# A change to a kernel

A Trainium2 kernel in Tile. Each change is traced through the code before it is run; then its result is given, and at the end why.

## The inputs

The reference program's inputs, by name, type and shape:

~~~text
x: float32 [2, 512, 1024]
ctx_4096: float32 [2, 1024, 1024]
g_xattn: float32 [1]
g_ffn: float32 [1]
L0_xattn_x1_scale: float32 [1]
L0_xattn_x1_zp: float32 [1]
L0_xattn_x2_scale: float32 [1]
L0_xattn_x2_zp: float32 [1]
L0_ffn_router_w: float32 [1024, 16]
L0_ffn_router_b: float32 [16]
L0_ffn_router_bias: float32 [16]
L0_ffn_ew1: float32 [16, 1024, 256]
L0_ffn_eb1: float32 [16, 256]
L0_ffn_ew2: float32 [16, 1024, 256]
L0_ffn_eb2: float32 [16, 256]
L0_ffn_ew3: float32 [16, 256, 1024]
L0_ffn_eb3: float32 [16, 1024]
L0_ffn_sw1: float32 [1024, 512]
L0_ffn_sb1: float32 [512]
L0_ffn_sw2: float32 [1024, 512]
L0_ffn_sb2: float32 [512]
L0_ffn_sw3: float32 [512, 1024]
L0_ffn_sb3: float32 [1024]
~~~

## The kernel

This version passes the check below. Parts that the changes do not touch are left out, as marked.

~~~python
from contextlib import ExitStack
import concourse.bass as bass
import concourse.tile as tile
from concourse import mybir
from concourse.bass import ds, ts
from concourse.masks import make_identity
from concourse._compat import with_exitstack
F32 = mybir.dt.float32
F32R = mybir.dt.float32r
BF16 = mybir.dt.bfloat16
U8 = mybir.dt.uint8
I32 = mybir.dt.int32
AF = mybir.ActivationFunctionType
ALU = mybir.AluOpType
AX = mybir.AxisListType
P = 128
D = 1024
KD = D // P
B = 2
S = 512
TB = S // P
NT = B * TB
E = 16
QC = 32
NQ = P // QC
G = 4
INTER = 256
EC = INTER // P
SC = 2 * INTER // P
NC = SC + 2 * EC
KH = KD // 2
EPS = 1e-5
PAD = 128
NSLAB = 17
NW2K = 7
LOWEST = -3.4028234663852886e38
LOADS = "x.1 x.3 c.0 c.1 x.2 c.2 c.3 c.4 c.5 c.6 c.7.0 c.7.1 w.1.1 x.4 b w.1.0 w.0.1 x.5 w.0.0"
START = """
# ... lines 39 to 75 left out
):
# ... lines 77 to 79 left out
    wide = ctx.enter_context(tc.tile_pool(name="wide", bufs=1))
    octs = ctx.enter_context(tc.tile_pool(name="octs", bufs=14))
    slabs = ctx.enter_context(tc.tile_pool(name="slabs", bufs=NSLAB))
    const = ctx.enter_context(tc.tile_pool(name="const", bufs=1))
    small = ctx.enter_context(tc.tile_pool(name="small", bufs=3))
    route = ctx.enter_context(tc.tile_pool(name="route", bufs=1))
    ps_mm = ctx.enter_context(tc.tile_pool(name="ps_mm", bufs=6, space=bass.MemoryType.PSUM))
    ps_tr = ctx.enter_context(tc.tile_pool(name="ps_tr", bufs=2, space=bass.MemoryType.PSUM))
    spill = ctx.enter_context(tc.tile_pool(name="spill", bufs=1, space=bass.MemoryType.DRAM))
    def slab(name, dtype, shape=(P, D)):
        return slabs.tile(list(shape), dtype, tag="slab", name=name)
    def octo(name, dtype, shape):
        return octs.tile(list(shape), dtype, tag="oct", name=name)
    zero = wide.tile([P, S], BF16, name="zero")
    ones = wide.tile([P, P], F32, name="ones")
    ident_b = wide.tile([P, P], BF16, name="ident_b")
    wide.tile([P, PAD], U8, name="pad")
    def bank(name, dtype=F32, shape=(P, 512)):
        return ps_mm.tile(list(shape), dtype, tag="mm", name=name)
    def tbank(name, dtype=F32, shape=(P, 512)):
        return ps_tr.tile(list(shape), dtype, tag="tr", name=name)
    sc_in = const.tile([P, 6], F32, name="sc_in")
    nc.sync.dma_start(sc_in, scal.partition_broadcast(P))
    X = [None] * NT
    x_after = [spill.tile([P, D], F32, name=f"x_after{t}") for t in range(NT)]
    h_dram = [spill.tile([P, KH, B * S], F32, name=f"h{n}") for n in ("shared", "routed")]
    h_all = [h_dram[c // SC][:, c % SC] for c in range(NC)]
    dq = [nc.sync]
    def load_x(t, parts=1):
        X[t] = slab(f"X{t}", F32)
        for h in range(parts):
            cols = ts(h, D // parts)
            dq[0].dma_start(X[t][:, cols], xf[ts(t, P), cols])
    mhalf = const.tile([P, 1], F32, name="mhalf")
    nc.vector.memset(mhalf, -0.5)
    warm = const.tile([P, 1], F32, name="warm")
    nc.scalar.activation(warm, mhalf, AF.Silu)
    ident = const.tile([P, P], F32, name="ident")
    make_identity(nc, ident)
    nc.scalar.copy(ident_b, ident)
    rs = const.tile([P, 4], F32, name="rs")
    nc.vector.reciprocal(rs, sc_in[:, 0:4])
    rs1, rs2 = rs[:, 0:1], rs[:, 2:3]
    nz = const.tile([P, 4], F32, name="nz")
    nc.vector.tensor_scalar(nz, sc_in[:, 0:4], -1.0, None, ALU.mult)
    z8 = const.tile([P, 4], U8, name="z8")
    nc.vector.tensor_copy(z8, sc_in[:, 0:4])
    zodd = const.tile([P, 4], F32, name="zodd")
    nc.vector.tensor_tensor(zodd, z8, sc_in[:, 0:4], ALU.is_equal)
    z1c, z2c, nz1, nz2 = sc_in[:, 1:2], sc_in[:, 3:4], nz[:, 1:2], nz[:, 3:4]
    def pick(eng):
        return {"act": nc.scalar, "dve": nc.vector, "pool": nc.gpsimd}[eng]
    def copy(eng, out, src):
        if eng == "act":
            nc.scalar.copy(out, src)
        else:
            pick(eng).tensor_copy(out, src)
    def centre(eng, out, q8, nz):
        if eng == "act":
            nc.scalar.activation(out, q8, AF.Identity, bias=nz)
        else:
            pick(eng).tensor_scalar(out, q8, nz, 1.0, ALU.add, ALU.mult)
    H = D // 2
    half = lambda h: ts(h, H)
# ... lines 144 to 147 left out
    def bn(t, h):
        if h == 0:
            st_[t] = small.tile([P, 2, 6], F32, name=f"st{t}", tag="st", bufs=4)
        nc.vector.bn_stats(st_[t][:, h, :], X[t][:, half(h)])
    def ag(t):
        mv_[t] = small.tile([P, 2], F32, name=f"mv{t}", tag="mv", bufs=4)
        nc.vector.bn_aggr(mv_[t], st_[t])
    def qa(t, eng):
        rb = [small.tile([P, 1], F32, name=f"{n}{t}", tag=n, bufs=4) for n in ("r", "qa", "qb")]
        ab_[t] = rb
        pick(eng).tensor_scalar(rb[0], mv_[t][:, 1:2], EPS, None, ALU.add)
    def qp(t):
        r = ab_[t][0]
        nc.gpsimd.tensor_tensor(r, r, mhalf, ALU.pow)
    def qr(t, eng):
        r, a, b = ab_[t]
        pick(eng).tensor_mul(a, r, rs1)
        pick(eng).tensor_scalar(b, mv_[t][:, 0:1], a, z1c, ALU.mult, ALU.subtract)
    def qn(t, eng):
        b = ab_[t][2]
        pick(eng).tensor_scalar(b, b, -1.0, None, ALU.mult)
    def q8(t, eng, h=None):
        if h in (0, None):
            q8_[t] = small.tile([P, D], U8, name=f"q8x{t}", tag="w2k", bufs=NW2K)
        a, b = ab_[t][1:]
        out, src = q8_[t][:, cols(h)], X[t][:, cols(h)]
        if eng == "act":
            nc.scalar.activation(out, src, AF.Identity, bias=b, scale=a)
        else:
            pick(eng).tensor_scalar(out, src, a, b, ALU.mult, ALU.subtract)
    def qc(t, eng, h=None):
        if h in (0, None):
            qx_[t] = small.tile([P, D], BF16, name=f"qx{t}", tag="w2k", bufs=NW2K)
        centre(eng, qx_[t][:, cols(h)], q8_[t][:, cols(h)], nz1)
    def qt(t, h=None):
        if h in (0, None):
            pq_[t] = tbank(f"pq{t}", BF16, (P, KD, P))
        for k in range(KD)[tiles(h)]:
            nc.tensor.transpose(pq_[t][:, k, :], qx_[t][:, ts(k, P)], ident_b)
    def qe(t, eng, h=None):
        copy(eng, qT[t // TB][:, t % TB, tiles(h)], pq_[t][:, tiles(h)])
    c8_, raws, qT, cq, acc = {}, {}, {}, {}, {}
    def c8(b, k, eng, h=None):
        if h in (0, None):
            c8_[b, k] = small.tile([P, D], U8, name=f"q8c{b}_{k}", tag="w2k", bufs=NW2K)
        out, src = c8_[b, k][:, cols(h)], raws[b, k][:, cols(h)]
        if eng == "act":
            nc.scalar.activation(out, src, AF.Identity, bias=z2c, scale=rs2)
        else:
            pick(eng).tensor_scalar(out, src, rs2, z2c, ALU.mult, ALU.add)
    def cc(b, k, eng, h=None):
        centre(eng, cq[b][k // KH][:, k % KH, cols(h)], c8_[b, k][:, cols(h)], nz2)
    def mm(t, k, h=None):
        b = t // TB
        if k == 0:
            acc[t] = [bank(f"at{t}_{h}") for h in range(2)]
        for h in range(2) if h is None else (h,):
            nc.tensor.matmul(
                acc[t][h], qT[b][:, t % TB, k, :], cq[b][k // KH][:, k % KH, half(h)], start=(k == 0), stop=(k == KD - 1)
            )
    sq_, md_, xn_, px_ = {}, {}, {}, {}
    def e(t, h):
        if h == 0:
            sq_[t] = [small.tile([P, 2], F32, name=f"{n}{t}", tag=n, bufs=4) for n in "sq"]
        xs = X[t][:, half(h)]
        nc.vector.scalar_tensor_tensor(
            xs, acc[t][h], cx_scale, xs, ALU.mult, ALU.add, accum_out=sq_[t][0][:, h : h + 1]
        )
    def sq(t, h):
        if h == 0:
            xn_[t] = slab(f"xn{t}", F32)
        s, q = sq_[t]
        nc.scalar.activation(
            xn_[t][:, half(h)], X[t][:, half(h)], AF.Square,
            bias=s[:, h : h + 1], scale=-float(H), accum_out=q[:, h : h + 1],
        )
    def fm(t, eng):
        s, eng = sq_[t][0], pick(eng)
        d = small.tile([P, 1], F32, name=f"d{t}", tag="d", bufs=4)
        eng.tensor_tensor(d, s[:, 0:1], s[:, 1:2], ALU.subtract)
        eng.tensor_scalar(d, d, d, H / 2.0, ALU.mult, ALU.mult)
        nm = small.tile([P, 1], F32, name=f"nm{t}", tag="nm", bufs=4)
        eng.tensor_scalar(nm, s[:, 0:1], s[:, 1:2], -1.0 / D, ALU.add, ALU.mult)
        md_[t] = nm, d
    def fc(t, eng):
        d = md_[t][1]
        pick(eng).tensor_scalar(d, sq_[t][1][:, 0:1], d, EPS * D * H * H, ALU.add, ALU.add)
    def fa(t, eng):
        d = md_[t][1]
        pick(eng).tensor_scalar(d, sq_[t][1][:, 1:2], d, 1.0 / (D * H * H), ALU.add, ALU.mult)
    def fr(t):
        d = md_[t][1]
        nc.gpsimd.tensor_tensor(d, d, mhalf, ALU.pow)
    def fn(t, h):
        nm, r = md_[t]
        nc.vector.tensor_scalar(xn_[t][:, half(h)], X[t][:, half(h)], nm, r, ALU.add, ALU.mult)
    def px(t, q, where="t"):
        px_[t, q] = (bank if where == "m" else tbank)(f"px{t}_{q}", F32, (P, 4, P))
        for k in range(4):
            nc.tensor.transpose(px_[t, q][:, k, :], xn_[t][:, ts(4 * q + k, P)], ident)
    def part(t):
        return slice(None), slice(None), ts(t % TB, P)
    def xh(t, q, eng):
        copy(eng, XH[t // TB][q][part(t)], px_[t, q])
    def xl(t, q):
        b, p = t // TB, part(t)
        nc.vector.tensor_tensor(XL[b][q][p], px_[t, q], XH[b][q][p].bitcast(F32), ALU.subtract)
    def xc(t, q):
        if not xs[1]:
            xs[1].extend(slab(f"xf1_{i}", F32, (P, 2, S)) for i in range(4))
        for i in range(2):
            nc.scalar.mul(xs[1][2 * q + i][:, :, ts(t % TB, P)], px_[t, q][:, ts(i, 2)], -1.0)
    def xd(t):
        nc.sync.dma_start(x_after[t], X[t])
    def ud(c, lo):
        nc.sync.dma_start(h_all[c][:, lo : lo + 256], sa_[c, lo])
    def split(raw, hi, lo):
        nc.scalar.copy(hi, raw)
        nc.vector.tensor_tensor(lo, raw, hi.bitcast(F32), ALU.subtract)
        return hi, lo
    def split_in_two(name, raw):
        return split(raw, *(slab(f"{name}{n}", F32R, tuple(raw.shape)) for n in "hl"))
    def split_in_one(name, raw):
        both = octo(name, F32R, (P, 2, *raw.shape[1:]))
        return split(raw, both[:, 0], both[:, 1])
    def load_up(name, w1, w2, c):
        raws = []
        for n, w in (("a", w1), ("b", w2)):
            raw = slab(f"{name}{n}{c}r", F32, (P, KD, P))
            dq[0].dma_start(raw, w(c))
            raws.append(raw)
        return raws
# ... lines 280 to 295 left out
    def temp(name, n=S):
        return small.tile([P, S], F32, name=name, tag="w2k", bufs=NW2K)[:, :n]
    def up_post(name, acc, b1, b2, n=S):
        sa = temp(name, n)
        nc.scalar.activation(sa, acc[0], AF.Silu, bias=b1)
        nc.vector.scalar_tensor_tensor(sa, acc[1], b2, sa, ALU.add, ALU.mult)
        return sa
    def prep_pair(name, wa, wb, W):
# ... lines 304 to 315 left out
        for n, t in (("32", wb), ("14", wa)):
            h, l = split_in_two(f"{name}t{n}", t)
            W[f"T{n[0]}"], W[f"T{n[1]}"] = (h[:, lo], l[:, lo]), (h[:, hi], l[:, hi])
            yield
    def half_product(p, a, w, first):
        (xh, xl), (wh, wl) = A[a], w
        for x, w, f, l in ((xh, wh, first, False), (xl, wh, False, False), (xh, wl, False, True)):
            for k in range(KH):
                nc.tensor.matmul(
                    p, w[:, k, :], x[:, k, :], start=f and k == 0, stop=l and k == KH - 1,
                    skip_group_check=not first,
                )
    W = {n: {} for n in range(NC)}
    firsts = {}
    def first_product(n):
        pa, pb, pc = firsts[n] = [bank(f"b{n}{i}") for i in "ABC"]
        half_product(pa, "A11", W[n]["B11"], True)
        return lambda: nc.scalar.copy(pb, pa)
    def pair(n, b1, b2, gates=None, between=(), keep=()):
        pa, pb, pc = firsts[n]
        between = iter(between)
        def product(p, a, w, first=False):
            half_product(p, a, W[n][w], first)
            meanwhile()
        def meanwhile():
            for step in next(between, ()):
                step()
        def gated(silu, b):
            if gates is not None:
                nc.gpsimd.tensor_tensor(silu, silu, gates[:, ts(b, S)], ALU.mult)
        def done(h, silu, b):
            got = keep[0] if keep and b == 0 else h
            nc.vector.tensor_tensor(got, h, silu, ALU.mult)
            nc.sync.dma_start(h_all[n][:, ts(b, S)], got)
        s1, s6, s7, s11 = (temp(f"b{n}{i}") for i in ("s1", "s6", "s7", "s11"))
        product(pb, "S2", "T2")
        nc.scalar.activation(s6, pb, AF.Identity, bias=b2)
        product(pa, "A12", "B21")
        nc.scalar.activation(s11, pa, AF.Silu, bias=b1)
        gated(s11, 0)
        product(pb, "S3", "T3")
        nc.scalar.activation(s7, pb, AF.Identity, bias=b2)
        product(pc, "S1", "T1", True)
        nc.vector.tensor_tensor(s7, pc, s7, ALU.add)
        product(pb, "A22", "T4")
        nc.scalar.activation(s1, pb, AF.Silu, bias=b1)
        gated(s1, 1)
        done(s7, s1, 1)
        if n + 1 < NC:
            copy_first = first_product(n + 1)
            meanwhile()
            copy_first()
        else:
            meanwhile()
        product(pc, "S4", "B22")
        nc.vector.tensor_tensor(s6, pc, s6, ALU.add)
        done(s6, s11, 0)
    def new_x(name):
        return [octo(f"{name}{q}", F32R, (P, KH, S)) for q in range(2)]
    XH, XL = [None] * B, [None] * B
    sw1c = lambda c: sw1[:, ts(c, P)].rearrange("(k p) n -> p k n", p=P)
    sw2c = lambda c: sw2[:, ts(c, P)].rearrange("(k p) n -> p k n", p=P)
    def load_w(c, i):
        wr.setdefault(c, {})[i] = slab(f"s{'ab'[i]}{c}r", F32, (P, KD, P))
        nc.sync.dma_start(wr[c][i], (sw1c, sw2c)[i](c))
    def load_c(b, k, h=None):
        if h in (0, None):
            if b == 0 or k < 6:
                if k % 2 == 0:
                    raws[b] = octo(f"cr{b}_{k}", F32, (P, 2, D))
                raws[b, k] = raws[b][:, k % 2]
            else:
                raws[b, k] = slab(f"cr{b}_{k}", F32)
        nc.sync.dma_start(raws[b, k][:, cols(h)], cx[b, ts(k, P), cols(h)])
    wsh = {}
    wr = {}
    NB = 2 * SC + 2 * E * EC
    br = const.tile([NB, P], F32, name="br")
    load_x(0, 2)
    for load in LOADS.split():
        kind, *at = load.split(".")
        at = [int(a) for a in at]
        if kind == "x":
            load_x(*at)
        elif kind == "c":
            load_c(0, *at)
        elif kind == "w":
            load_w(*at)
        else:
            nc.sync.dma_start(br, hbias)
    tg = const.tile([P, 2], F32, name="tg")
    nc.scalar.activation(tg, sc_in[:, 4:6], AF.Tanh)
    cx_scale = const.tile([P, 1], F32, name="cx_scale")
    nc.vector.tensor_mul(cx_scale, sc_in[:, 0:1], sc_in[:, 2:3])
    nc.vector.tensor_mul(cx_scale, cx_scale, tg[:, 0:1])
    tgf = tg[:, 1:2]
    bT = const.tile([P, NB], F32, name="bT")
    sb1c = lambda c: bT[:, c : c + 1]
    sb2c = lambda c: bT[:, SC + c : SC + c + 1]
    def sup_mm(c, b, lo=0, n=S, i=(0, 1), then=None):
        return up_mm("s", c, b, wsh[c], lo, n, i, then)
    def sup_post(c, b, got, lo=0, n=S):
        h = up_post(f"sa{c}_{b}_{lo}", got, sb1c(c), sb2c(c), n)
        nc.sync.dma_start(h_all[c][:, b * S + lo : b * S + lo + n], h)
    nc.vector.memset(zero, 0.0)
    pz, pb_, up_, sa_ = [], [], {}, {}
    def kb(n):
        if not pz:
            pz.append(bank("pz"))
        for _ in range(n):
            nc.tensor.matmul(pz[0], zero[:, :P], zero, start=True, stop=True)
    def pb():
        pb_.append(tbank("pbt", F32, (P, NB)))
        nc.tensor.transpose(pb_[0], br, ident[:NB, :NB])
    def bt():
        nc.scalar.copy(bT, pb_[0])
    def wh(c, i, h, eng):
        if h == 0:
            both = octo(f"s{'ab'[i]}{c}", F32R, (P, 2, KD, P))
            wsh.setdefault(c, [None, None])[i] = both[:, 0], both[:, 1]
        copy(eng, wsh[c][i][0][:, ts(h, 4)], wr[c][i][:, ts(h, 4)])
    def wl(c, i, h, eng):
        (hi, lo), k = wsh[c][i], ts(h, 4)
        pick(eng).tensor_tensor(lo[:, k], wr[c][i][:, k], hi[:, k].bitcast(F32), ALU.subtract)
    def um(c, lo, i, p):
        if p == 0:
            up_[c, lo, i] = bank(f"sp{c}_{lo}_{i}")[:, :256]
        hi, lo_ = wsh[c][i]
        w, x = ((hi, XH), (hi, XL), (lo_, XH))[p]
        for k in range(KD):
            nc.tensor.matmul(
                up_[c, lo, i], w[:, k, :], x[0][k // KH][:, k % KH, lo : lo + 256],
                start=p == 0 and k == 0, stop=p == 2 and k == KD - 1,
            )
    def us(c, lo):
        sa_[c, lo] = temp(f"sa{c}_{lo}", 256)
        nc.scalar.activation(sa_[c, lo], up_[c, lo, 0], AF.Silu, bias=sb1c(c))
    def ug(c, lo):
        nc.vector.scalar_tensor_tensor(sa_[c, lo], up_[c, lo, 1], sb2c(c), sa_[c, lo], ALU.add, ALU.mult)
    def ld():
        for k in range(KD):
            load_c(1, k)
        load_x(6)
        load_x(7)
    def lw():
        nc.sync.dma_start(rwf[:, :, :E], rw.rearrange("(k p) e -> p k e", p=P))
        nc.sync.dma_start(rb4[:E], rvec[0:E].unsqueeze(1))
        nc.sync.dma_start(rbi, rvec[E : 2 * E].partition_broadcast(P))
    def lv():
        for i in range(2):
            load_w(2, i)
    rwf = const.tile([P, KD, QC], F32, name="rwf")
    rb4 = const.tile([P, 1], F32, name="rb4")
    rbi = const.tile([P, E], F32, name="rbi")
    tie_i = const.tile([P, E], I32, name="tie_i")
    tie = const.tile([P, E], F32, name="tie")
    lowest = const.tile([P, NT * E], F32, name="lowest")
    nc.gpsimd.memset(rb4, 0.0)
    nc.gpsimd.memset(rwf, 0.0)
    def rc():
        nc.gpsimd.memset(ones, 1.0)
        nc.gpsimd.iota(tie_i, pattern=[[-1, E]], base=E, channel_multiplier=0)
        nc.gpsimd.tensor_copy(tie, tie_i)
        nc.gpsimd.memset(lowest, LOWEST)
    def stage(b):
        qT[b] = octo(f"qT{b}", BF16, (P, TB, KD, P))
        cq[b] = [octo(f"cq{b}_{q}", BF16, (P, KH, D)) for q in range(2)]
    def lz():
        raw3.extend(load_up("s", sw1c, sw2c, 3))
    def pw():
        last = small.tile([P, 1], F32, name="last", tag="last", bufs=1)
        for t in (4, 6):
            nc.gpsimd.tensor_copy(last, xn_[t][:, D - 1 : D])
        xs[0].extend(router_x(0, nc.gpsimd))
    def xx(b):
        XH[b], XL[b] = new_x(f"XH{b}"), new_x(f"XL{b}")
# ... lines 492 to 495 left out
    def rt(name, shape=(P, NT, E), dtype=F32):
        full = shape == (P, NT, E)
        return route.tile(list(shape), dtype, name=name, tag="full" if full else name, bufs=8 if full else 1)
    def over(v, n=E):
        return v.unsqueeze(2).to_broadcast([P, NT, n])
    def router_x(b, eng):
        xs = []
        for i in range(4):
            x = slab(f"xf{b}_{i}", F32, (P, 2, S))
            eng.tensor_tensor(
                x, XH[b][i // 2][:, ts(i % 2, 2)].bitcast(F32), XL[b][i // 2][:, ts(i % 2, 2)].bitcast(F32), ALU.add
            )
            xs.append(x)
        return xs
    def router_logits(b, lT, xs, sign=1.0):
        pl = bank(f"pl{b}")
        for k in range(KD):
            q = k % NQ
            nc.tensor.matmul(
                pl[ts(q, QC)], rwf[:, k, :], xs[k // 2][:, k % 2], start=k < NQ, stop=k >= KD - NQ
            )
        lT.append(temp(f"lT{b}"))
        nc.scalar.activation(lT[b], pl, AF.Identity, bias=rb4, scale=sign)
    def router_turn(lT):
        logits = rt("logits")
        for b in range(B):
            plt = tbank(f"plt{b}", F32, (P, TB, NQ, QC))
            for t in range(TB):
                nc.tensor.transpose(plt[:, t], lT[b][:, ts(t, P)], ident)
            nc.vector.tensor_reduce(
                logits[:, ts(b, TB)], plt[:, :, :, :E].rearrange("p t q e -> p t e q"), AX.X, ALU.add
            )
        return logits
    def first_max(name, v, n):
        m = rt(f"{name}m", (P, NT))
        nc.vector.tensor_reduce(m, v, AX.X, ALU.max)
        o = rt(f"{name}o", (P, NT, n))
        nc.vector.tensor_tensor(o, v, over(m, n), ALU.is_equal)
        order = tie[:, E - n :].unsqueeze(1).to_broadcast([P, NT, n])
        nc.vector.tensor_mul(o, o, order)
        nc.vector.tensor_reduce(m, o, AX.X, ALU.max)
        nc.vector.tensor_tensor(o, order, over(m, n), ALU.is_equal)
        return o
    key = route.tile([P, E], F32, name="key")
    gate = route.tile([P, NT, E], F32, name="gate")
    n_chosen = route.tile([P, 1], I32, name="n_chosen")
    def choose(plt):
        mx = rt("mx", (P, NT))
        nc.vector.tensor_reduce(mx, plt, AX.X, ALU.max)
        ex = rt("ex")
        nc.vector.tensor_tensor(ex, plt, over(mx), ALU.subtract)
        nc.scalar.activation(ex, ex, AF.Exp)
        sm = rt("sm", (P, NT))
        nc.vector.tensor_reduce(sm, ex, AX.X, ALU.add)
        nc.vector.reciprocal(sm, sm)
        score = rt("score")
        nc.vector.tensor_mul(score, ex, over(sm))
        nc.vector.tensor_add(score, score, rbi.unsqueeze(1).to_broadcast([P, NT, E]))
        low = lowest.rearrange("p (t e) -> p t e", e=E)
        gm = rt("gm", (P, NT, G))
        nc.vector.tensor_reduce(gm, score.rearrange("p t (g e) -> p t g e", g=G), AX.X, ALU.max)
        go = first_max("g1", gm, G)
        nc.vector.copy_predicated(gm, go.bitcast(I32), low[:, :, :G])
        go2 = first_max("g2", gm, G)
        nc.vector.tensor_add(go, go, go2)
        kept = rt("kept")
        nc.vector.tensor_copy(
            kept.rearrange("p t (g e) -> p t g e", g=G), go.unsqueeze(3).to_broadcast([P, NT, G, E // G])
        )
        masked = rt("masked")
        nc.vector.tensor_copy(masked, low)
        nc.vector.copy_predicated(masked, kept.bitcast(I32), score)
        sel = first_max("e1", masked, E)
        nc.vector.copy_predicated(masked, sel.bitcast(I32), low)
        sel2 = first_max("e2", masked, E)
        nc.vector.tensor_add(sel, sel, sel2)
        nc.vector.tensor_mul(gate, score, sel)
        return sel
    def count(sel):
        pcn = tbank("pcn", F32, (P, NT, E))
        nc.tensor.matmul(pcn, ones, sel, start=True, stop=True)
        cnt = rt("cnt", (P, E))
        nc.vector.tensor_reduce(cnt, pcn.rearrange("p t e -> p e t"), AX.X, ALU.add)
        nc.vector.tensor_scalar(cnt, cnt, 0.0, None, ALU.is_gt)
        nc.vector.tensor_mul(key, cnt, tie)
        n = rt("n", (P, 1))
        nc.vector.tensor_reduce(n, cnt, AX.X, ALU.add)
        nc.vector.tensor_copy(n_chosen, n)
    def next_expert(j):
        m = rt(f"m{j}", (P, 1))
        nc.vector.tensor_reduce(m, key, AX.X, ALU.max)
        ei = rt(f"ei{j}", (P, 1), I32)
        nc.vector.tensor_scalar(ei, m, -1.0, float(E), ALU.mult, ALU.add)
        oh = rt(f"oh{j}", (P, E))
        nc.vector.tensor_scalar(oh, tie, m, None, ALU.is_equal)
        nc.vector.scalar_tensor_tensor(key, key, m, key, ALU.is_lt, ALU.mult)
        gj = rt(f"gj{j}")
        nc.vector.tensor_mul(gj, gate, oh.unsqueeze(1).to_broadcast([P, NT, E]))
        gv = rt(f"gv{j}", (P, NT))
        nc.vector.tensor_reduce(gv, gj, AX.X, ALU.add)
        bs = rt(f"bs{j}", (P, 2, EC, E))
        nc.vector.tensor_mul(
            bs, bT[:, 2 * SC :].rearrange("p (w e c) -> p w c e", w=2, c=EC),
            oh.unsqueeze(1).unsqueeze(1).to_broadcast([P, 2, EC, E]),
        )
        bv = rt(f"bv{j}", (P, 2, EC))
        nc.vector.tensor_reduce(bv, bs, AX.X, ALU.add)
        return dq[0].value_load(ei[0:1, 0:1], min_val=0, max_val=E - 1), gv, bv
    def expert_up(e):
        return [(lambda c, w=w: w[ds(e, 1), :, ts(c, P)].rearrange("o (k p) n -> p (o k) n", p=P)) for w in (ew1, ew2)]
    manual = ctx.enter_context(ExitStack())
    manual.enter_context(tc.manual_schedule())
    for step in START.split():
        name, *args = step.split(".")
        do[name](*(int(a) if a.isdigit() else a for a in args))
    prep = [None]
    def begin(n, raws):
        prep[0] = prep_pair(f"b{n}", *raws, W[n])
        next(prep[0])
    def go():
        next(prep[0], None)
    got = sup_mm(0, 1, i=(0,))
    begin(3, raw3)
    go()
    go()
    go()
    go()
    lT, turned = [], []
    for b in range(B):
        router_logits(b, lT, xs[b], (1.0, -1.0)[b])
    got += sup_mm(0, 1, i=(1,), then=lambda: turned.append(router_turn(lT)))
    sel = choose(turned[0])
    sup_post(0, 1, got)
    got1 = sup_mm(1, 1, i=(0,))
    got1 += sup_mm(1, 1, i=(1,), then=lambda: count(sel))
    chosen = [next_expert(j) for j in range(2)]
    a11, a12, a21, a22 = xs[0][:2], xs[0][2:], xs[1][:2], xs[1][2:]
    s1, s2, s3, s4 = a22, a11, a21, a12
    A = {"A11": (XH[0][0], XL[0][0]), "A12": (XH[0][1], XL[0][1]), "A22": (XH[1][1], XL[1][1])}
    def add_x(out, p):
        for i in range(2):
            nc.gpsimd.dma_start(out[i], p[i], accum_op=ALU.add)
    def split_x(name, src):
        hi, lo = A[name] = [octo(f"{name}{n}", F32R, (P, KH, S)) for n in "hl"]
        for i in range(2):
            split(src[i], hi[:, ts(i, 2)], lo[:, ts(i, 2)])
    add_x(s1, a21)
    add_x(s3, a11)
    add_x(s2, s1)
    add_x(s4, s2)
    split_x("S2", s2)
    sup_post(1, 1, got1)
    split_x("S3", s3)
    got2 = sup_mm(2, 1, i=(0,))
    copy_first = first_product(3)
    nc.tensor.matmul(firsts[3][1], zero[:, :P], zero, start=True, stop=True)
    copy_first()
    got2 += sup_mm(2, 1, i=(1,))
    sup_post(2, 1, got2)
    g_row = [spill.tile([B * S], F32, name=f"g_row{j}") for j in range(2)]
    gates = [None] * 2
    raws_up = {}
    def load_block(n):
        j, c = divmod(n - SC, EC)
        raws_up[n] = load_up(f"e{j}", *expert_up(chosen[j][0]), c)
    def load_gates(j):
        gates[j] = slab(f"gates{j}", F32)
        nc.sync.dma_start(gates[j], g_row[j].partition_broadcast(P))
    load_block(SC)
    for j in range(2):
        nc.sync.dma_start(g_row[j].rearrange("(t p) -> p t", p=P), chosen[j][1])
    def expert_row(w, e, c=None):
        if c is None:
            return w[ds(e, 1), :].rearrange("o d -> (o d)").partition_broadcast(P)
        return w[ds(e, 1), ts(c, P), :].rearrange("o p d -> (o p) d")
    PR = 67
    rowsets = {}
    def load_rows():
        g, e = rowsets["G"], rowsets["E"] = [slab(f"{n}rows", F32) for n in "GE"]
        nc.gpsimd.memset(g, 0.0)
        nc.gpsimd.memset(e, 0.0)
        for q in range(3):
            nc.gpsimd.memset(g[32 * q : 32 * q + 1], 1.0)
        row = lambda v, n: v[n : n + 65 : 32]
        nc.sync.dma_start(row(e, 0), sb3.partition_broadcast(3))
        for j in range(2):
            nc.sync.dma_start(row(g, j + 1), g_row[j].partition_broadcast(3))
            nc.sync.dma_start(row(e, j + 1), eb3[ds(chosen[j][0], 1), :].rearrange("o d -> (o d)").partition_broadcast(3))
    def split_rows(n, low):
        raw = rowsets[n]
        both = rowsets[n] = slab(f"{n}both", F32R)
        cl = half(0) if n == "D" else slice(None)
        nc.scalar.copy(both[:PR, cl], raw[:PR, cl])
        l = slice(low, low + 3)
        nc.vector.tensor_tensor(both[l, cl], raw[l, cl], both[l, cl].bitcast(F32), ALU.subtract)
    def less_rows():
        e = rowsets["E"]
        d = rowsets["D"] = slab("Drows", F32)
        nc.vector.tensor_tensor(d[:PR, half(0)], e[:PR, half(0)], e[:PR, half(1)], ALU.subtract)
    def bias_mm(p, t, h, cl=slice(None), first=False):
        e = rowsets["D"][:PR, half(0)] if h == 2 else rowsets["E"][:PR, half(h)]
        nc.tensor.matmul(
            p, rowsets["G"][:PR, ts(t, P)], e[:, cl], start=first, stop=False, skip_group_check=True
        )
    f = lambda fn, *a, **k: (lambda: fn(*a, **k))
    pair(3, sb1c(3), sb2c(3), None, (
        [f(split_x, "S1", s1)],
        [f(lambda: begin(SC, raws_up[SC]))],
        [f(split_x, "S4", s4)],
        [go],
        [go],
        [go, f(load_block, SC + 1), f(load_gates, 0), load_rows],
        [go],
    ))
    def in_oct(name, dtype=F32):
        b = octo(name, dtype, (P, KH, S))
        return [b[:, 0:2], b[:, 2:4]]
    def in_slabs(name, dtype=F32):
        return [slab(f"{name}{i}", dtype, (P, 2, S)) for i in range(2)]
    def h_part(routed, b, i):
        return h_dram[routed][:, ts(i, 2), ts(b, S)]
    def w3_part(routed, h, i):
        if routed:
            return ew3[ds(chosen[i][0], 1), :, half(h)].rearrange("o (k p) d -> p (o k) d", p=P)
        return sw3[ts(i, 2 * P), half(h)].rearrange("(k p) d -> p k d", p=P)
    R, HI, LO = {}, {}, {}
    def fetch(name, part, *at, buf=in_oct, parts=(0, 1)):
        if parts[0] == 0:
            R[name] = buf(f"r{name}")
        for i in parts:
            nc.sync.dma_start(R[name][i], part(*at, i))
    def add_part(name, part, *at, parts=(0, 1)):
        for i in parts:
            nc.gpsimd.dma_start(R[name][i], part(*at, i), accum_op=ALU.add)
    def high(name, buf=in_oct, parts=(0, 1)):
        if parts[0] == 0:
            HI[name] = buf(f"{name}h", F32R)
        for i in parts:
            nc.scalar.copy(HI[name][i], R[name][i])
    def low(name, buf=in_oct, parts=(0, 1)):
        if parts[0] == 0:
            LO[name] = buf(f"{name}l", F32R)
        for i in parts:
            nc.vector.tensor_tensor(LO[name][i], R[name][i], HI[name][i].bitcast(F32), ALU.subtract)
    def scaled(name, src, by, buf=in_oct):
        R[name] = buf(f"r{name}")
        for i in range(2):
            nc.scalar.mul(R[name][i], R[src][i], by)
    def less(name, p, q, at):
        R[name] = R[at]
        for i in range(2):
            nc.vector.tensor_tensor(R[name][i], R[p][i], R[q][i], ALU.subtract)
    def down_mm(p, t, a, b, first, cl=slice(None)):
        for k in range(KH):
            (ah, al), (bh, bl) = ((m[k // 2][:, k % 2] for m in (HI[n], LO[n])) for n in (a, b))
            for i, (x, w) in enumerate(((ah, bh), (ah, bl), (al, bh))):
                nc.tensor.matmul(
                    p, x[:, ts(t, P)], w[:, cl], start=first and k == 0 and i == 0, stop=k == KH - 1 and i == 2,
                    skip_group_check=not first,
                )
    def down_load(t):
        X[t] = slab(f"Y{t}", F32)
        nc.sync.dma_start(X[t], x_after[t])
    def down_add(p, t, h, store, cl=None):
        cl = half(h) if cl is None else slice(h * H + cl.start, h * H + cl.stop)
        nc.vector.scalar_tensor_tensor(X[t][:, cl], p, tgf, X[t][:, cl], ALU.mult, ALU.add)
        if store:
            nc.sync.dma_start(of[ts(t, P), cl], X[t][:, cl])
    def before_last():
        fetch("A11", h_part, 0, 0, buf=in_slabs)
        fetch("B11", w3_part, 0, 0, buf=in_slabs)
    between = {n: [[] for _ in range(7)] for n in range(SC, NC)}
    for n in range(SC, NC - 1):
        between[n][0].append(f(lambda n=n: begin(n + 1, raws_up[n + 1])))
        for k in (1, 2, 3, 4):
            between[n][k].append(go)
        if n + 2 < NC:
            between[n][5].append(f(load_block, n + 2))
    steps = [between[n][k] for n in range(SC, NC) for k in range(7)]
    steps[12] += [f(split_rows, "G", 64), less_rows]
    steps[13] += [f(split_rows, "E", 32), f(split_rows, "D", 32)]
    steps[19].append(before_last)
    last = between[NC - 1]
    one, two = (0,), (1,)
    last[0] += [f(fetch, "B12", w3_part, 0, 1, buf=in_slabs)]
    last[1] += [f(high, "A11"), f(low, "A11", in_slabs, one)]
    last[2] += [f(low, "A11", in_slabs, two), f(high, "B11", parts=one)]
    last[3] += [f(low, "B11", in_slabs, one), f(scaled, "nS3", "A11", -1.0), f(add_part, "nS3", h_part, 0, 1)]
    last[3] += [f(fetch, "B21", w3_part, 1, 0), f(fetch, "A12", h_part, 1, 0, parts=one)]
    last[4] += [f(high, "B11", parts=two), f(low, "B11", in_slabs, two)]
    last[5] += [f(high, "A12", parts=one), f(low, "A12", parts=one), f(fetch, "B22", w3_part, 1, 1, buf=in_slabs)]
    last[6] += [f(high, "B21"), f(low, "B21", parts=one)]
    def load_last_a12():
        nc.sync.dma_start(R["A12"][1][:, 0], h_all[NC - 2][:, ts(0, S)])
    last[4].append(load_last_a12)
    for n in range(SC, NC):
        j, c = divmod(n - SC, EC)
        bv = chosen[j][2]
        if c == 0 and j == 1:
            load_gates(1)
        keep = []
        if n == NC - 1:
            last[4].append(lambda: keep.append(R["A12"][1][:, 1]))
        pair(n, bv[:, 0, c : c + 1], bv[:, 1, c : c + 1], gates[j], between[n], keep)
    def product(p, a, b, first, post, meanwhile, bias=None):
        for t, steps in zip(range(TB), meanwhile):
            if bias:
                bias_mm(p[t], bias[0] * TB + t, bias[1])
            down_mm(p[t], t, a, b, first)
            post(t)
            for step in steps:
                step()
    high("A12", parts=two)
    low("A12", parts=two)
    scaled("S2", "nS3", 1.0)
    add_part("S2", h_part, 1, 1)
    for t in range(TB):
        down_load(t)
    pa = [tbank(f"pa{t}") if t < 2 else bank(f"pa{t}") for t in range(TB)]
    pb = [bank(f"pb{t}") for t in range(TB)]
    product(pa, "A11", "B11", True, lambda t: nc.scalar.copy(pb[t], pa[t]), (
        [f(low, "B21", parts=two), f(less, "T1", "B12", "B11", "B11")],
        [f(less, "nT3", "B12", "B22", "B12")],
        [f(less, "T2", "B22", "T1", "B22"), f(high, "T2", parts=one)],
        [f(low, "T2", parts=one), f(high, "T2", parts=two), f(low, "T2", parts=two)],
    ))
    fetch("A22", h_part, 1, 1)
    fetch("S1", h_part, 0, 1)
    add_part("S1", h_part, 1, 1)
    product(pa, "A12", "B21", False, lambda t: down_add(pa[t], t, 0, True), (
        [f(high, "S2"), f(low, "S2", parts=one)],
        [f(low, "S2", parts=two), f(scaled, "S4", "S2", -1.0), f(add_part, "S4", h_part, 1, 0)],
        [f(high, "nS3"), f(low, "nS3", in_slabs, one)], [f(low, "nS3", in_slabs, two)],
    ), (0, 0))
    product(pb, "S2", "T2", False, lambda t: down_add(pb[t], t, 1, False), (
        [f(high, "nT3"), f(low, "nT3", parts=one)], [f(low, "nT3", parts=two)],
        [f(less, "T4", "B21", "T2", "B21")], [f(high, "T4"), f(low, "T4", parts=one)],
    ))
    for t in range(TB, NT):
        down_load(t)
    fetch("B22b", w3_part, 1, 1)
    product(pb, "nS3", "nT3", False, lambda t: down_add(pb[t], TB + t, 1, False), (
        [f(low, "T4", parts=two)], [f(high, "A22"), f(low, "A22", parts=one)], [f(low, "A22", parts=two)],
        [f(high, "S1"), f(low, "S1", parts=one)],
    ), (1, 1))
    product(pb, "A22", "T4", False, lambda t: down_add(pb[t], TB + t, 0, True), (
        [f(low, "S1", parts=two), f(high, "T1")], [f(low, "T1", parts=one)], [f(low, "T1", parts=two)],
        [f(high, "S4"), f(low, "S4", parts=one)],
    ), (1, 2))
    pc = [tbank(f"pc{t}") if t < 2 else bank(f"pc{t}") for t in range(TB)]
    product(pc, "S1", "T1", True, lambda t: down_add(pc[t], TB + t, 1, True), (
        [f(low, "S4", parts=two), f(high, "B22b")], [f(low, "B22b", parts=one)], [f(low, "B22b", parts=two)], [],
    ))
    product(pc, "S4", "B22b", False, lambda t: down_add(pc[t], t, 1, True), [[]] * (TB - 1), (0, 1))
    for i, cl in enumerate((slice(0, 256), slice(256, 512))):
        p = bank(f"pe{i}")[:, :256]
        bias_mm(p, TB - 1, 1, cl, True)
        down_mm(p, TB - 1, "S4", "B22b", False, cl)
        if i == 0:
            down_add(pc[TB - 1], TB - 1, 1, False)
        down_add(p, TB - 1, 1, True, cl)
    manual.close()
    def attention_exact(b):
        cqs = []
        for k in range(KD):
            if k % 2 == 0:
                two = octo(f"cg{b}_{k}", F32, (P, 2, D))
            c = two[:, k % 2]
            dq[0].dma_start(c, cx[b, ts(k, P), :])
            c8_[b, k] = small.tile([P, D], U8, name=f"q8g{b}_{k}", tag="w2k", bufs=NW2K)
            nc.vector.tensor_scalar(c8_[b, k], c, rs2, z2c, ALU.mult, ALU.add)
            nc.vector.tensor_scalar(c, c8_[b, k], z2c, None, ALU.subtract)
            cqs.append(c)
        xx(b)
        for t in range(b * TB, b * TB + TB):
            load_x(t)
            for h in range(2):
                bn(t, h)
            ag(t)
            qa(t, "pool")
            qp(t)
            qr(t, "pool")
            q8(t, "dve")
            q = slab(f"qy{t}", F32)
            nc.vector.tensor_scalar(q, q8_[t], z1c, None, ALU.subtract)
            qyT = slab(f"qyT{t}", F32, (P, KD, P))
            for h in range(2):
                pt = tbank(f"pqy{t}_{h}", F32, (P, 4, P))
                for k in range(4):
                    nc.tensor.transpose(pt[:, k, :], q[:, ts(4 * h + k, P)], ident)
                nc.scalar.copy(qyT[:, ts(h, 4), :], pt)
            acc[t] = [bank(f"ay{t}_{h}") for h in range(2)]
            for k in range(KD):
                for h in range(2):
                    nc.tensor.matmul(
                        acc[t][h], qyT[:, k, :], cqs[k][:, half(h)], start=(k == 0), stop=(k == KD - 1)
                    )
            for h in range(2):
                e(t, h)
                sq(t, h)
            fm(t, "pool")
            fc(t, "pool")
            fa(t, "pool")
            fr(t)
            for h in range(2):
# ... lines 901 to 903 left out
                xl(t, h)
    def mlp(name, n, up, down, b1, b2, row, scale):
        bb = slab(f"{name}bias", F32)
        dq[0].dma_start(bb, row)
        for t in range(NT):
            nc.vector.scalar_tensor_tensor(X[t], bb, scale(t), X[t], ALU.mult, ALU.add)
        for c in range(n):
            w = [split_in_one(f"{name}w{i}_{c}", raw) for i, raw in enumerate(load_up(name, *up, c))]
            h = slab(f"{name}h{c}", F32)
            for b in range(B):
                sa = up_post(f"{name}sa{c}_{b}", up_mm(name, c, b, w), b1(c), b2(c))
                nc.vector.tensor_copy(h[:, ts(b, S)], sa)
            hh, hl = split_in_one(f"{name}hs{c}", h)
            raw = slab(f"{name}d{c}", F32)
            dq[0].dma_start(raw, down(c))
            wh, wl = split_in_one(f"{name}ds{c}", raw)
            for t in range(NT):
                for i in range(2):
                    p = bank(f"{name}q{c}_{t}_{i}")
                    for x, y, first, last in ((hh, wh, True, False), (hh, wl, False, False), (hl, wh, False, True)):
                        nc.tensor.matmul(p, x[:, ts(t, P)], y[:, half(i)], start=first, stop=last)
                    xs = X[t][:, half(i)]
                    nc.vector.scalar_tensor_tensor(xs, p, scale(t), xs, ALU.mult, ALU.add)
    bad = rt("bad", (P, 1), I32)
    badf = rt("badf", (P, 2))
    nc.vector.tensor_tensor(badf[:, 0:1], zodd[:, 1:2], zodd[:, 3:4], ALU.mult)
    nc.vector.tensor_scalar(badf[:, 1:2], n_chosen, 2.0, None, ALU.is_le)
    nc.vector.tensor_tensor(badf[:, 0:1], badf[:, 0:1], badf[:, 1:2], ALU.mult)
    nc.vector.tensor_copy(bad, badf[:, 0:1])
    fits = nc.values_load(bad[0:1, 0:1], min_val=0, max_val=1)
    dq[0] = nc.gpsimd
    with tc.If(fits < 1):
        for b in range(B):
# ... lines 937 to 941 left out
        mlp(
            "s", SC, (sw1c, sw2c), lambda c: sw3[ts(c, P), :], sb1c, sb2c,
            sb3.partition_broadcast(P), lambda t: tgf,
        )
        n_exp = nc.values_load(n_chosen[0:1, 0:1], min_val=2, max_val=E)
        with tc.For_i(0, n_exp):
            e_, gv, bv = next_expert(2)
            nc.vector.tensor_scalar(gv, gv, tgf, None, ALU.mult)
            mlp(
                "e", EC, expert_up(e_), lambda c: expert_row(ew3, e_, c),
                lambda c: bv[:, 0, c : c + 1], lambda c: bv[:, 1, c : c + 1],
                expert_row(eb3, e_), lambda t: gv[:, t : t + 1],
            )
        for t in range(NT):
            for h in range(2):
                dq[0].dma_start(of[ts(t, P), half(h)], X[t][:, half(h)])
_OUTS = [((2, 512, 1024), "float32")]
def _pack(i):
    import numpy as _np
    cat = lambda *names: _np.concatenate([_np.asarray(i[n]).reshape(-1) for n in names])
    return [
        i["x"],
# ... lines 964 to 977 left out
def kernel(**inputs):
# ... lines 979 to 982 left out
    from concourse.bass_utils import run_bass_kernel_spmd as _run
    nc = _bacc.Bacc("TRN2", target_bir_lowering=False, num_devices=1)
    arrays, args = {}, []
    for n, a in enumerate(_pack(inputs)):
        a = _np.ascontiguousarray(a)
        arrays[f"in_{n}_dram"] = a
        args.append(nc.dram_tensor(f"in_{n}_dram", a.shape, _mybir.dt.from_np(a.dtype), kind="ExternalInput").ap())
    for i, (shape, dtype) in enumerate(_OUTS):
        dt = _mybir.dt.from_np(_np.dtype(dtype))
        args.append(nc.dram_tensor(f"out_{i}_dram", shape, dt, kind="ExternalOutput").ap())
# ... lines 993 to 998 left out
~~~

## The check

Each version is built for the chip and then run in the instruction-level simulator with its race detector on. The run must end, and the outputs must be finite and agree with the reference within bounds. A version can fail by a data race, a semaphore race, a deadlock, NaN or inf, wrong values, a read of memory that it has not written, or a refusal by the build. The simulator fills memory that was never written with NaN and refuses most reads of bytes that still belong to an earlier tile. Tile gives a tile its slot at its first write; tiles of one tag take their slots in the order in which the code first writes them, while other ready work may be reordered; a deadlock over slots is found when the kernel is built.

## Change 1, to the kernel above

~~~diff
--- before.py
+++ after.py
@@ -668,35 +668,29 @@
         if c is None:
             return w[ds(e, 1), :].rearrange("o d -> (o d)").partition_broadcast(P)
         return w[ds(e, 1), ts(c, P), :].rearrange("o p d -> (o p) d")
-    PR = 67
-    rowsets = {}
+    NEARLY = 5
+    bias_rows, bias_scales, early = [], [], []
     def load_rows():
-        g, e = rowsets["G"], rowsets["E"] = [slab(f"{n}rows", F32) for n in "GE"]
-        nc.gpsimd.memset(g, 0.0)
-        nc.gpsimd.memset(e, 0.0)
-        for q in range(3):
-            nc.gpsimd.memset(g[32 * q : 32 * q + 1], 1.0)
-        row = lambda v, n: v[n : n + 65 : 32]
-        nc.sync.dma_start(row(e, 0), sb3.partition_broadcast(3))
+        bias_rows.extend(slab(f"brow{j}", F32) for j in range(3))
+        nc.sync.dma_start(bias_rows[0], sb3.partition_broadcast(P))
         for j in range(2):
-            nc.sync.dma_start(row(g, j + 1), g_row[j].partition_broadcast(3))
-            nc.sync.dma_start(row(e, j + 1), eb3[ds(chosen[j][0], 1), :].rearrange("o d -> (o d)").partition_broadcast(3))
-    def split_rows(n, low):
-        raw = rowsets[n]
-        both = rowsets[n] = slab(f"{n}both", F32R)
-        cl = half(0) if n == "D" else slice(None)
-        nc.scalar.copy(both[:PR, cl], raw[:PR, cl])
-        l = slice(low, low + 3)
-        nc.vector.tensor_tensor(both[l, cl], raw[l, cl], both[l, cl].bitcast(F32), ALU.subtract)
-    def less_rows():
-        e = rowsets["E"]
-        d = rowsets["D"] = slab("Drows", F32)
-        nc.vector.tensor_tensor(d[:PR, half(0)], e[:PR, half(0)], e[:PR, half(1)], ALU.subtract)
-    def bias_mm(p, t, h, cl=slice(None), first=False):
-        e = rowsets["D"][:PR, half(0)] if h == 2 else rowsets["E"][:PR, half(h)]
-        nc.tensor.matmul(
-            p, rowsets["G"][:PR, ts(t, P)], e[:, cl], start=first, stop=False, skip_group_check=True
-        )
+            nc.sync.dma_start(bias_rows[j + 1], expert_row(eb3, chosen[j][0]))
+            g = rt(f"bg{j}", (P, NT))
+            nc.vector.tensor_scalar(g, chosen[j][1], tgf, None, ALU.mult)
+            bias_scales.append(g)
+        early.append(slab("early", F32))
+    def add_bias(y, t, h):
+        for row, by in zip(bias_rows, (tgf, *(g[:, t : t + 1] for g in bias_scales))):
+            nc.gpsimd.scalar_tensor_tensor(y, row[:, half(h)], by, y, ALU.mult, ALU.add)
+    def early_bias(i, k):
+        t, h = divmod(i, 2)
+        y, at = early[0][:, half(i % 2)], x_after[t][:, half(h)]
+        if k == 0:
+            nc.sync.dma_start(y, at)
+        elif k == 1:
+            add_bias(y, t, h)
+        else:
+            nc.sync.dma_start(at, y)
     f = lambda fn, *a, **k: (lambda: fn(*a, **k))
     pair(3, sb1c(3), sb2c(3), None, (
         [f(split_x, "S1", s1)],
@@ -704,7 +698,7 @@
         [f(split_x, "S4", s4)],
         [go],
         [go],
-        [go, f(load_block, SC + 1), f(load_gates, 0), load_rows],
+        [go, f(load_block, SC + 1), f(load_gates, 0)],
         [go],
     ))
     def in_oct(name, dtype=F32):
@@ -772,8 +766,10 @@
         if n + 2 < NC:
             between[n][5].append(f(load_block, n + 2))
     steps = [between[n][k] for n in range(SC, NC) for k in range(7)]
-    steps[12] += [f(split_rows, "G", 64), less_rows]
-    steps[13] += [f(split_rows, "E", 32), f(split_rows, "D", 32)]
+    steps[0].append(load_rows)
+    for k in (2, 1, 0):
+        for i in range(2 * NEARLY):
+            steps[2 + 7 * i // 4 + (0, 1, 3)[k]].append(f(early_bias, i, k))
     steps[19].append(before_last)
     last = between[NC - 1]
     one, two = (0,), (1,)
@@ -797,10 +793,8 @@
         if n == NC - 1:
             last[4].append(lambda: keep.append(R["A12"][1][:, 1]))
         pair(n, bv[:, 0, c : c + 1], bv[:, 1, c : c + 1], gates[j], between[n], keep)
-    def product(p, a, b, first, post, meanwhile, bias=None):
+    def product(p, a, b, first, post, meanwhile):
         for t, steps in zip(range(TB), meanwhile):
-            if bias:
-                bias_mm(p[t], bias[0] * TB + t, bias[1])
             down_mm(p[t], t, a, b, first)
             post(t)
             for step in steps:
@@ -826,31 +820,33 @@
         [f(high, "S2"), f(low, "S2", parts=one)],
         [f(low, "S2", parts=two), f(scaled, "S4", "S2", -1.0), f(add_part, "S4", h_part, 1, 0)],
         [f(high, "nS3"), f(low, "nS3", in_slabs, one)], [f(low, "nS3", in_slabs, two)],
-    ), (0, 0))
+    ))
     product(pb, "S2", "T2", False, lambda t: down_add(pb[t], t, 1, False), (
         [f(high, "nT3"), f(low, "nT3", parts=one)], [f(low, "nT3", parts=two)],
         [f(less, "T4", "B21", "T2", "B21")], [f(high, "T4"), f(low, "T4", parts=one)],
     ))
     for t in range(TB, NT):
         down_load(t)
+    for h in range(2):
+        for t in range(NEARLY, NT):
+            add_bias(X[t][:, half(h)], t, h)
     fetch("B22b", w3_part, 1, 1)
     product(pb, "nS3", "nT3", False, lambda t: down_add(pb[t], TB + t, 1, False), (
         [f(low, "T4", parts=two)], [f(high, "A22"), f(low, "A22", parts=one)], [f(low, "A22", parts=two)],
         [f(high, "S1"), f(low, "S1", parts=one)],
-    ), (1, 1))
+    ))
     product(pb, "A22", "T4", False, lambda t: down_add(pb[t], TB + t, 0, True), (
         [f(low, "S1", parts=two), f(high, "T1")], [f(low, "T1", parts=one)], [f(low, "T1", parts=two)],
         [f(high, "S4"), f(low, "S4", parts=one)],
-    ), (1, 2))
+    ))
     pc = [tbank(f"pc{t}") if t < 2 else bank(f"pc{t}") for t in range(TB)]
     product(pc, "S1", "T1", True, lambda t: down_add(pc[t], TB + t, 1, True), (
         [f(low, "S4", parts=two), f(high, "B22b")], [f(low, "B22b", parts=one)], [f(low, "B22b", parts=two)], [],
     ))
-    product(pc, "S4", "B22b", False, lambda t: down_add(pc[t], t, 1, True), [[]] * (TB - 1), (0, 1))
+    product(pc, "S4", "B22b", False, lambda t: down_add(pc[t], t, 1, True), [[]] * (TB - 1))
     for i, cl in enumerate((slice(0, 256), slice(256, 512))):
         p = bank(f"pe{i}")[:, :256]
-        bias_mm(p, TB - 1, 1, cl, True)
-        down_mm(p, TB - 1, "S4", "B22b", False, cl)
+        down_mm(p, TB - 1, "S4", "B22b", True, cl)
         if i == 0:
             down_add(pc[TB - 1], TB - 1, 1, False)
         down_add(p, TB - 1, 1, True, cl)
~~~

### Trace

1. Hunks in order.
   - `load_rows` now fills three `brow` slabs and two route tiles, `bg0` and `bg1`, and creates one slab, `early`. `split_rows`, `less_rows` and `bias_mm` go; `add_bias` (Pool) and `early_bias` (SP DMA plus Pool) come.
   - `pair(3)` no longer calls `load_rows`.
   - `steps[12]` and `steps[13]` lose their splits. `steps[0]` gets `load_rows`, and thirty `early_bias` calls are placed.
   - `product` loses `bias`.
   - Four call sites drop the bias tuple, late `add_bias` calls run on `X[5..7]`, and `pe` takes `down_mm(..., True, cl)`.

2. Step indices. `SC=4`, `NC=8`, so `steps` has 28 lists. `2 + 7 * i // 4` gives load steps 2,3,5,7,9,10,12,14,16,17 for i=0..9; adds fall one later and stores three later. The last store is at step 20, inside pair 6, well before `down_load`. All indices exist.

3. Does a load overwrite a half of `early` before its store is issued? The half is `i % 2`, so i and i+2 share it.
   - i=0 stores at 5 and i=2 loads at 5. i=3 stores at 10 and i=5 loads at 10. i=4 stores at 12 and i=6 loads at 12. i=7 stores at 17 and i=9 loads at 17.
   - The outer loop `for k in (2, 1, 0)` appends every store before every add and load, so in a shared step the store comes first in program order.
   - The other pairs are a step or more apart: i=1 stores at 6 and i=3 loads at 7; i=2 stores at 8 and i=4 loads at 9; i=5 stores at 13 and i=7 loads at 14; i=6 stores at 15 and i=8 loads at 16.
   - The Trainium skill's page on DMA says two DMAs on one queue are not ordered and that the completion semaphore is needed. `early` is a tracked tile, so Tile emits that wait.

4. DRAM side. `x_after[t]` is a `spill` tile written by `xd`, whose calls sit in the unprinted START. The load, store and later `nc.sync.dma_start(X[t], x_after[t])` all name that same tile, giving tracked RAW, WAR and WAW edges. `manual_schedule` fixes order; it removes no dependency shown here.

5. Who writes the new operands?
   - `bias_rows[0]` comes from `sb3`; rows 1 and 2 come through `expert_row(eb3, chosen[j][0])`, whose `c is None` branch flattens one row and broadcasts it to 128 partitions.
   - The index came from `dq[0].value_load` with `dq[0]` equal to `nc.sync`, and these DMAs are on `nc.sync`.
   - `bg{j}` is `gv` (P, NT) times `tgf`; `gv{j}` has its own tag per j, so 0 and 1 survive.
   - `load_rows` runs in pair 4's first `meanwhile`; the first add is at step 3.

6. Is every token and half biased exactly once? Early i=0..9 covers t=0..4, both halves. Late `range(NEARLY, NT)` covers 5,6,7, both halves, after `down_load` of 4..7 and before the products that add to them. The old form put the bias in PSUM and multiplied by `tgf`; the new one adds tgf·sb3 + (gv·tgf)·eb3 to x. The sums are equal, and the old `D` rows (h=2) are no longer needed since h=0 gets its own row half.

7. PSUM. `pe0` and `pe1` previously started with the bias matmul. Now `down_mm` with `first` True sets `start` at k=0, i=0 and `stop` at k=3, i=2, one complete group in its own bank, so stale bits are cleared as the skill's PSUM page requires. The products with first False still accumulate on `pa`, `pb` and `pc`, whose earlier matmuls set the bits (for `pb`, seeded by the ACT copy as before). A `bias_mm` with start False was only another addend, so nothing waits on it.

8. Pool operands. `nc.gpsimd.scalar_tensor_tensor` has SBUF operands only: `row`, a [P,1] scalar, and `y` in place with identical patterns. Nothing is in PSUM, which Pool may not touch. The Trainium skill does not say this op is barred from Pool. Consecutive Pool adds on one `y` go partition by partition, so no core reads another's share, and Tile tracks the RAW besides.

9. SBUF space in bytes, padded to 32.
   - octs 14×8192 = 114688; slabs 17×4096 = 69632; `w2k` 7×2048 = 14336; wide 1920; const about 3360; other small 1312; route about 6784. Total 212032 against about 212,800.
   - Two `bg` tiles add 64, giving 212096. The sum fits on printed lines, with the same unseen lines as before.

10. Can 17 slabs run out? In `prep_pair` the printed tail gives 4 T slabs per block; the B splits are unseen.
    - In the passing version at `last[0]`: T 4, gates 1, row slabs 3, A11/B11/B12 6, leaving at most 3 for B of block 7.
    - In the new version that point has 3 `brow` and no `early` (last store at step 20), an equal load.
    - The riskiest point is step 19, where `before_last` adds 4 while `early` lives: T(7) 4, B(7) up to 3, B22(6) about 1, gates 1, `brow` 3, `early` 1, plus 4 makes 17. It fits exactly.
    - At steps 7 and 14, T 4, B(n) 3, raws 2, gates 1, the next block's splits 2 or 3, and 4 bias slabs make 16 or 17.
    - The count rests on B22 taking one slab; a larger share would strain the old `last[0]` too.

11. Slot order and queue cycles. SP's store waits on a Pool add, and the Pool add waits on the SP load issued a step earlier. Pool's `gated` work waits on ACT and gates. Each wait points backwards in program order, so no loop forms. The late adds end the `brow` lives sooner than `Gboth`, `Eboth` and `Dboth` ended, which eases the tail.

12. Leftover names. `PR`, `rowsets` and `bias_mm` have no printed use left. `f` passes i and k as arguments, so no late binding occurs.

13. Weighing. No fault is met on the printed lines. The riskiest access is the reload of an `early` half in the step of its store, closed by the store-first order of `for k in (2, 1, 0)` plus tile tracking. The residual risk is the slab count at step 19, which reaches 17 without exceeding it, and the legality of the Pool op. The forecast is a pass.

Verdict before the run: it passes the check (chance of passing: 81 in 100).

### Result

The version was refused by the build.

~~~text
ValueError: I-1886: Engine Pool is invalid for TensorScalarPtr instruction. Must be DVE. A scalar_tensor_tensor runs only on the Vector engine (DVE), and the compiler refuses the program. Use nc.vector.scalar_tensor_tensor
  line 342, in meanwhile: step()
  line 694, in <lambda>: f = lambda fn, *a, **k: (lambda: fn(*a, **k))
  line 691, in early_bias: add_bias(y, t, h)
  line 684, in add_bias: nc.gpsimd.scalar_tensor_tensor(y, row[:, half(h)], by, y, ALU.mult, ALU.add)
~~~

## Trying a fix

The build message says that Engine Pool is invalid for TensorScalarPtr, the form a scalar_tensor_tensor takes here, and that the instruction must be on DVE. Line 684 issues it from `add_bias` as `nc.gpsimd.scalar_tensor_tensor`; line 691 reached it from `early_bias` through `meanwhile`, so the first early add, i=0 at step 3, stops the build. Step 8 weighed the memories and core shares but left the engine's legality open. Change 1 brought this line in. A repair has to supply the same x plus row times scale. The body of `add_bias` serves both the early and the late calls, so one line mends them all; a Pool pair of multiply and add would need a further product buffer in a tight SBUF. Every other printed scalar_tensor_tensor is already on nc.vector.

~~~diff
--- before.py
+++ after.py
@@ -682,5 +682,5 @@
     def add_bias(y, t, h):
         for row, by in zip(bias_rows, (tgf, *(g[:, t : t + 1] for g in bias_scales))):
-            nc.gpsimd.scalar_tensor_tensor(y, row[:, half(h)], by, y, ALU.mult, ALU.add)
+            nc.vector.scalar_tensor_tensor(y, row[:, half(h)], by, y, ALU.mult, ALU.add)
     def early_bias(i, k):
         t, h = divmod(i, 2)
~~~

The Vector engine already runs this form in `down_add`, with an in-place fp32 operand and a [P,1] scalar, so the refusal should go. No tile or byte is added. The adds now stand in Vector's queue and wait only for work written earlier, so no cycle is expected. What remains is what the refusal may have hidden: four bias slabs from pair 4 onward against 17 slots, with the B splits of `prep_pair` unprinted. That count is the main doubt. Chance of passing: 80 in 100.

The patched version passed the check.

The run confirms that `add_bias` builds and passes on the Vector engine, and that the slots suffice; it was not run on a chip. The patch cures the fault for the check and keeps the change, giving up only Pool as the adder: the adds now stand in Vector's queue. The forecast's "four bias slabs from pair 4 onward" is too wide: `early` has its last store at step 20, in pair 6.

## Why change 1 failed

The build's message gives the deciding rule: a `scalar_tensor_tensor` must be on the Vector engine, whatever its operands, shapes and memory. The call is refused while the program is being traced, before any order or slot is judged. Before the change the bias was added by TensorE in `bias_mm`, and each printed `scalar_tensor_tensor` was written on `nc.vector`, so the pairing never arose.

On a chip. The build refuses this version, so no program exists and nothing reaches a chip.

The trace in hindsight. Step 8 went wrong. It checked memory, scalar shape and the in-place pattern, then took the lack of a quoted bar as permission; that Pool has the instruction was assumed. Step 13 still listed "the legality of the Pool op" as a residual risk, but gave it little weight.

The printed code gave a warning, not proof. Each printed `scalar_tensor_tensor` of the passing kernel, in `e`, `up_post`, `ug`, `next_expert`, `down_add` and `mlp`, is written on `nc.vector`, while the helpers that use `pick(eng)` or `nc.gpsimd` issue `tensor_scalar`, `tensor_tensor`, `tensor_mul`, `tensor_copy`, `memset`, `iota` or DMAs. The new line was the first printed one to put this form on Pool.

The slot doubt of steps 10 and 13 did not come true: the patched version has the same slabs and passed.

To carry over. When a change issues `scalar_tensor_tensor` on Pool or any engine other than the Vector engine, check that the engine accepts that instruction at all before its operands: the build's message allows it only on the Vector engine.
